# Selective-scan mixing block followed by a mixture-of-experts feed-forward layer

A Trainium2 kernel in raw Bass, and a series of changes to it. Each change is traced through the code, then its result is given.

The first phase runs four batches through projections, a short convolution, softplus step sizes and 128 scan steps, each covering two states for one block of 128 channels. `first_phase` sorts all work by an estimated time, and each engine walks its own part of that list; `grab` picks PSUM banks by those estimates. The real order comes from counting semaphores: producers increment them, and consumers and reusers of a buffer wait for a count, with `claim` doing this for PSUM banks. Banks 0 to 3 serve the scans, in pairs alternating by step, with column 0 of each pair's second bank zero before each scan. The second phase gathers tokens for 32 pairs of experts, applies gate, up and down matmuls from weight slots that the sync queue fills, and scatters the weighted sums back with accumulating DMAs.

## The inputs

The reference program's inputs, by name, type and shape:

~~~text
x: float32 [4, 512, 512]
ctx_1024: float32 [4, 512, 256]
L0_xattn_in_proj_w: float32 [512, 256]
L0_xattn_conv_w: float32 [512, 1, 4]
L0_xattn_conv_b: float32 [512]
L0_xattn_x_proj_w: float32 [48, 512]
L0_xattn_dt_proj_w: float32 [512, 16]
L0_xattn_dt_proj_b: float32 [512]
L0_xattn_A_log: float32 [512, 16]
L0_xattn_D: float32 [512]
L0_ffn_gate_w: float32 [64, 512]
L0_ffn_w_gate: float32 [64, 512, 352]
L0_ffn_w_up: float32 [64, 512, 352]
L0_ffn_w_down: float32 [64, 352, 512]
L0_ffn_sw_gate: float32 [512, 704]
L0_ffn_sw_up: float32 [512, 704]
L0_ffn_sw_down: float32 [704, 512]
~~~

## The kernel

This version passes the check below. Parts that the changes do not touch are left out, as marked.

~~~python
from contextlib import ExitStack
import math
import concourse.bass as bass
from concourse import mybir
F32 = mybir.dt.float32
BF16 = mybir.dt.bfloat16
U32 = mybir.dt.uint32
ALU = mybir.AluOpType
ACT = mybir.ActivationFunctionType
AX_X = mybir.AxisListType.X
P = 128
B, L, H = 4, 512, 512
DM, DI, NS, DR = 256, 512, 16, 16
TAPS = 4
E, K, I, CAP = 64, 6, 352, 64
IS = 704
T = B * L
EPS = 1e-5
DC = DI // P
LT = L // P
HC = H // P
NB = 2
NG = NS // NB
STEPS = NG * DC
NQ = B * STEPS
NC = B * DC
ISC = [P] * (IS // P) + [IS % P]
NI = len(ISC)
NPAIR = E // 2
THIRDS = [len(range(c, I, 3)) for c in range(3)]
RING = 5
REPS = 3
XBS = 3
BYV = 2
WARM = 44
ASLOTS = 19
RW = H + E
XMAX = 20.0
LOW = -3.0e38
LOWER = -3.3e38
def build(nc, x, ctx_1024, in_proj_w, conv_w, conv_b, x_proj_w, dt_proj_w, dt_proj_b, A_log, D,
          gate_w, w_gate, w_up, w_down, sw_gate, sw_up, sw_down, out):
    bc_dram = nc.dram_tensor("bc_rows", [B, 2 * NS, L], F32, kind="Internal").ap()
    xn_dram = nc.dram_tensor("xn_rows", [T + P, RW], F32, kind="Internal").ap()
    with ExitStack() as ctx:
        ctx.enter_context(nc.allow_non_contiguous_dma(reason="small parameter loads"))
        def sb(name, shape, dt=F32):
            return ctx.enter_context(nc.sbuf_tensor(name, shape, dt))
        def sem(name):
            return ctx.enter_context(nc.semaphore(name))
        GW, SLOT = HC * I, 3 * H
        EARLY = 10 * 1024
        SCAN = 4 * 1024 + RING * NB * L + 2 * REPS * NB * L
        ARENA = EARLY + SCAN + LT * DI + XBS * LT * H
        arena = sb("arena", [P, ARENA])
        at = [0]
        def flat(a):
            return a.rearrange("p a b -> p (a b)")
        def carve(words):
            a = arena[:, at[0]:at[0] + words]
            at[0] += words
            return a
# ... lines 63 to 73 left out
        R = [carve(NB * L).rearrange("p (n l) -> p n l", n=NB) for _ in range(RING)]
# ... lines 75 to 86 left out
        SLOTS = len(slots)
# ... lines 88 to 146 left out
        ps = ctx.enter_context(nc.psum_tensor("ps", [P, 8, 512], F32))
# ... lines 148 to 171 left out
        BANK = {}
        def grab(key, ready, hold):
            best = None
            for bank, spans in held.items():
                t = ready
                for a, z in sorted(spans):
                    if a < t + hold and t < z:
                        t = z
                if best is None or t < best[1]:
                    best = bank, t
            bank, t = best
            held[bank].append((t, t + hold))
            BANK[key] = bank
            return t
        def step_of(q):
            b, st = divmod(q, STEPS)
            half, st = divmod(st, STEPS // 2)
            return b, 2 * half + st % 2, st // 2
        def sums_by(b, c):
            return "dve" if b == 0 and c < BYV else "pool"
        def by_vector(q):
            return q % 2 == 1 or q % STEPS in (6, 14, 22)
        def first_phase():
            parts = []
            after = []
            def add(time, engine, kind, b, c=None):
                parts.append((round(time, 6), len(parts), engine, kind, b, c))
            for q in range(NQ):
                b, k, g = step_of(q)
                add(q - 1.8, "pool", "dbu", b, q)
                add(q - 1.3, "act", "dA", b, q)
                add(q, "dve", "scan", b, q)
# ... lines 204 to 216 left out
            for b in range(B):
                s0 = STEPS * b
                p0 = s0 - STEPS
                if b:
                    add(p0 + 4, "sp", "ctx_load", b)
                t = grab(("ctx", b, 0), p0 + 6.2, 0.6)
                t1 = grab(("ctx", b, 1), t, 0.6)
                add(t, "pe", "ctx", b, 0)
                add(t + 0.3, "act", "ctx", b, 0)
                add(t1, "pe", "ctx", b, 1)
                add(t1 + 0.3, "act", "ctx", b, 1)
                t = t1 + 0.6
                for k in range(DC):
                    if b == 0:
                        BANK["inproj", b, k] = 4 + k
                    else:
                        t = grab(("inproj", b, k), t, 1.4)
                    add(t, "pe", "inproj", b, k)
                    add(t + 0.4, "act", "acc", b, k)
                    add(t + 0.75, "dve", "conv", b, k)
                    t += 0.45
                t = math.ceil(t + 0.3) + 0.71
                for k in range(DC):
                    add(t + 0.01 * k, "act", "u", b, k)
                t = grab(("xdbl", b, None), t + 1.0, 1.2)
                add(t, "pe", "xdbl", b)
                add(t + 0.9, "act", "xdbl", b)
                add(t + 1.1, "sp", "bc_store", b)
                for half in range(2):
                    r = (s0 - 14.8 if b else s0 - 14) if half == 0 else s0 + 1.2
                    r = max(r, t + 1.2)
                    for h in range(2):
                        k = 2 * half + h
                        r = grab(("dt", b, k), r, 0.9)
                        add(r, "pe", "dt", b, k)
                        add(r + 0.35, "act", "xdt", b, k)
                        add(r + 0.75, "act", "exp", b, k)
                        add(r + 1.2, "act", "ln", b, k)
                        add(r + 1.75, sums_by(b, k), "c", b, k)
                        add(r + 2.35, sums_by(b, k), "sp", b, k)
                        add(r + 2.75, sums_by(b, k), "dt", b, k)
                        add(r + 3.35, sums_by(b, k), "dtu", b, k)
                        add(r + 1.75, "act", "du", b, k)
                        r += 1.7
                for c in range(LT):
                    add(s0 + 2.9 + c, "dve", "zstats", b, c)
                add(s0 + 6.9, "dve", "zaggr", b)
                add(s0 + 7.75, "act", "znorm", b)
                t = s0 + 8.71
                for k in range(DC):
                    add(t + 0.01 * k, "act", "zs", b, k)
                for k in range(DC):
                    t = grab(("zT", b, k), t + 0.4, 0.5)
                    add(t, "pe", "zT", b, k)
                    add(t + 0.25, "act", "zT", b, k)
# ... lines 272 to 359 left out
        PARTS = first_phase()
        def mine(engine):
            return [(kind, b, c) for _, _, e, kind, b, c in PARTS if e == engine]
        def step_at(b, k, g):
            return STEPS * b + STEPS // 2 * (k // 2) + 2 * g + k % 2
        def pool_weighs(q):
            return sum(not by_vector(n) for n in range(q + 1))
        def vector_weighs(q):
            return q + 1 - pool_weighs(q)
        def weighed(engine, q):
            engine.wait_ge(s["cs_odd"], vector_weighs(q)) if by_vector(q) else engine.wait_ge(s["cs_even"], pool_weighs(q))
        ITEMS = [("gate", NI - 1)] + [("up", c) for c in range(NI)] + [("down", c) for c in range(LT)]
        OVER = 28
        UPS0, DOWNS0 = (B - 1) * NI, (B - 1) * LT
        def items(q):
            lo, hi = [len(ITEMS) * min(n, OVER) // OVER for n in (q, q + 1)]
            return range(lo, hi)
        def downs(n):
            return max(0, n - NI - 1)
        def turn_of(n):
            return [q for q in range(NPAIR) if n in items(q)][0]
        def added(d):
            return turn_of(NI + 1 + d) + d + 1
        def scattered(q):
            return q + downs(items(q).stop) + 1
        PIECES = []
# ... lines 386 to 390 left out
        AT = {p: n for n, p in enumerate(PIECES)}
        def place(what, q, e):
            a = slots[AT[what, q, e] % SLOTS]
            if what == "down":
                return a.rearrange("p (c h) -> p c h", c=3)
            return a[:, 0:GW].rearrange("p (c i) -> p c i", c=HC)
        def loaded(engine, what, q, e):
            n = AT[what, q, e]
            engine.wait_ge(w_in[n % SLOTS], 16 * (n // SLOTS + (2 if n == len(PIECES) - 1 else 1)))
        block = ctx.enter_context(nc.Block())
        def softplus_sum(engine, E, kind, b, c):
            i = DC * b + c
            if i == BYV:
                engine.wait_ge(s[{"c": "c_ready", "sp": "sum_add", "dt": "dt_ready", "dtu": "dtu_ready"}[kind]], i)
            if kind == "c":
                engine.wait_ge(s["wm_ready"], i + 1)
                E.tensor_tensor(rest[c % 2], ex[c % 2], rest[c % 2], ALU.subtract).then_inc(s["c_ready"], 1)
            elif kind == "sp":
                engine.wait_ge(s["c_ready"], i + 1)
                engine.wait_ge(s["ln_ready"], i + 1)
                E.tensor_tensor(rest[c % 2], dtu[c], rest[c % 2], ALU.add).then_inc(s["sum_add"], 1)
            elif kind == "dt":
                engine.wait_ge(s["sum_add"], i + 1)
                engine.wait_ge(s["xdt_ready"], i + 1)
                E.tensor_tensor(dt[c], dt[c], rest[c % 2], ALU.add).then_inc(s["dt_ready"], 1)
            else:
                engine.wait_ge(s["dt_ready"], i + 1)
                engine.wait_ge(s["u_ready"], i + 1)
                E.tensor_tensor(dtu[c], dt[c], u[c], ALU.mult).then_inc(s["dtu_ready"], 1)
        @block.sync
        def _(sp):
            def load(dst, src, sm):
                return sp.dma_start(dst, src).then_inc(sm, 16)
            load(cin, ctx_1024[0].rearrange("(t p) d -> p t d", p=P), s["ctx_in"])
            load(raw_win, in_proj_w.rearrange("(c p) d -> p c d", p=P), s["par_in"])
            load(raw_gw, gate_w, s["par_in"])
            sp.wait_ge(s["par_in"], 16 * 9)
            for j in range(XBS):
                load(xb[j], x[j].rearrange("(t p) c -> p t c", p=P), x_in[j])
            sp.wait_ge(s["raw_set"], 1)
            load(xn_dram[T:T + P, 0:H].rearrange("(t p) c -> p t c", p=CAP),
                 zeros[:, None, :].to_broadcast([CAP, P // CAP, H]), s["init_in"])
            load(xn_dram[T:T + P, H:RW].rearrange("(t p) c -> p t c", p=CAP),
                 zeros[:, None, 0:E].to_broadcast([CAP, P // CAP, E]), s["init_in"])
            load(out[T:T + P, :].rearrange("(t p) c -> p t c", p=CAP),
                 zeros[:, None, :].to_broadcast([CAP, P // CAP, H]), s["init_in"])
            load(swg, sw_gate.rearrange("(p c) i -> p c i", c=HC), s["sw_in"])
            load(swu, sw_up.rearrange("(p c) i -> p c i", c=HC), s["sw_in"])
            load(swd[:, 0:NI - 1, :], sw_down[0:(NI - 1) * P].rearrange("(c p) h -> p c h", p=P), s["sw_in"])
            load(swd[0:IS % P, NI - 1, :], sw_down[(NI - 1) * P:IS], s["sw_in"])
# ... lines 441 to 453 left out
            for kind, b, c in mine("sp"):
# ... lines 455 to 481 left out
                elif kind == "piece":
                    if c == 0:
                        sp.wait_ge(s["zT_mm"], NC)
                        sp.wait_ge(s["duT_mm"], NC)
                        sp.wait_ge(s["bc_st"], 16 * B)
                        sp.wait_ge(s["dtu_ready"], NC)
                    elif c == 7:
                        sp.wait_ge(s["dA_done"], NQ)
# ... lines 490 to 502 left out
            sp.wait_ge(s["scat"], 16 * scattered(NPAIR - 1))
            sp.wait_ge(s["out_st"], 16 * B)
            sp.wait_ge(s["xn_st"], 16 * B)
            sp.wait_ge(s["sc_st"], 16 * B)
            sp.wait_ge(s["init_in"], 16 * 3)
        @block.tensor
        def _(pe):
            freed = {}
            def claim(bank):
                if bank < 4 and bank not in freed:
                    pe.wait_ge(s["scan_done"], NQ)
                    weighed(pe, NQ - 1)
                for sm, n in freed.get(bank, ()):
                    pe.wait_ge(sm, n)
            def transpose(dst, src, **kw):
                k = src.shape[0]
                return nc.tensor.matmul(dst, src, ident[0:k, 0:k], is_transpose=True, **kw)
            def flip(bank, cols, srcs):
                for n, a in enumerate(srcs):
                    m, k = a.shape[1], a.shape[0]
                    done = transpose(ps[0:m, bank, cols + n * k:cols + (n + 1) * k], a, start=True, stop=True)
                return done
            pe.wait_ge(s["const"], 1)
            for n in range(WARM):
                transpose(ps[:, 5, 0:P], ident[:], start=True, stop=True)
            pe.wait_ge(s["par_in"], 16 * 9)
            for m in range(2):
                flip(m, 0, [raw_win[:, c, m * P:(m + 1) * P] for c in range(DC)]).then_inc(s["pre_t"], 1)
            flip(2, 0, [raw_gw[:, c::HC] for c in range(HC)]).then_inc(s["pre_t"], 1)
            flip(3, 0, [raw_xp[:, c * P:(c + 1) * P] for c in range(DC)])
            flip(3, 400, [raw_vec]).then_inc(s["pre_t"], 1)
            flip(4, 0, [raw_dtw[:, c, :] for c in range(DC)]).then_inc(s["pre_t"], 1)
            pe.wait_ge(s["pre_ev"], 6)
            for kind, b, c in mine("pe"):
                i = DC * b + c if isinstance(c, int) else None
                bank = BANK.get((kind, b, None if kind in ("table", "logits") else c))
                if kind == "ctx":
                    if c == 0:
# ... lines 541 to 543 left out
                    freed[bank] = [(s["ctxT_ready"], 2 * b + c + 1)]
                elif kind == "inproj":
                    claim(bank)
                    pe.wait_ge(s["ctxT_ready"], 2 * b + 2)
                    for m in range(2):
                        mm = nc.tensor.matmul(ps[:, bank, :], winT[:, m, c * P:(c + 1) * P], ctxT[:, m, :],
                                              start=(m == 0), stop=(m == 1))
                    mm.then_inc(s["inproj_mm"], 1)
                    freed[bank] = [(s["conv_done"], i + 1)]
                elif kind == "xdbl":
                    claim(bank)
                    for k in range(DC):
                        pe.wait_ge(s["u_ready"], DC * b + k + 1)
                        mm = nc.tensor.matmul(ps[0:DR + 2 * NS, bank, :], xpT[:, k, :], u[k],
                                              start=(k == 0), stop=(k == DC - 1))
                    mm.then_inc(s["xdbl_mm"], 1)
                    freed[bank] = [(s["xdbl_ready"], b + 1)]
                elif kind == "dt":
                    claim(bank)
                    pe.wait_ge(s["xdbl_ready"], b + 1)
                    nc.tensor.matmul(ps[:, bank, :], dtwT[:, c * P:(c + 1) * P], xdbl[0:DR, :],
                                     start=True, stop=True).then_inc(s["dt_mm"], 1)
                    freed[bank] = [(s["xdt_ready"], i + 1)]
                elif kind == "duT":
                    pe.wait_ge(s["du_ready"], i + 1)
# ... lines 569 to 665 left out
            def tokens(q):
                j = q % 2
                pe.wait_ge(xg_in[j], 16 * (q // 2 + 1))
                if q:
                    pe.wait_ge(s["xgT_ready"], q)
                flip(0, 0, [xg[j][:, k:H:HC] for k in range(HC)]).then_inc(s["xgT_mm"], 1)
            def gate_up_mm(q):
                pe.wait_ge(s["xgT_ready"], q + 1)
                for n, what in enumerate(("gate", "up")):
                    for e in range(2):
                        loaded(pe, what, q, e)
                    if q:
                        pe.wait_ge(s["silu_ready" if n == 0 else "h_ready"], q)
                    for k in range(HC):
                        for e in range(2):
# ... lines 681 to 684 left out
            def acts(q):
                j = q % 2
                pe.wait_ge(s["h_ready"], q + 1)
                if q:
                    pe.wait_ge(s["hT_ready"], q)
                for n, m in enumerate(THIRDS):
                    transpose(ps[0:m, 1, n * P:(n + 1) * P], hh[j][:, n:I:3], start=True, stop=True)
                nc.tensor.matmul(ps[:, 1, 3 * P:4 * P], idf[:, q:q + 1].to_broadcast([P, P]), ident[:],
                                 start=True, stop=True).then_inc(s["hT_mm"], 1)
            def down_mm(q):
                j = q % 2
                pe.wait_ge(s["hT_ready"], q + 1)
                for e in range(2):
                    loaded(pe, "down", q, e)
                if q >= 2:
                    pe.wait_ge(s["ys_ready"], q - 1)
                for k, m in enumerate(THIRDS):
                    for e in range(2):
                        mm = nc.tensor.matmul(ps[64 * e:64 * e + 64, 6 + j, :], hT[j][0:m, k, 64 * e:64 * e + 64],
                                              place("down", q, e)[0:m, k, :], start=(k == 0), stop=(k == 2))
                mm.then_inc(s["y2_mm"], 1)
            def merge(q):
                j = q % 2
                pe.wait_ge(s["yw_ready"], q + 1)
                pe.wait_ge(s["same_ready"], q + 1)
                nc.tensor.matmul(ps[:, 6 + j, :], same[j], yw[j], start=True, stop=True).then_inc(s["merged_mm"], 1)
            def shared(n):
                what, c = ITEMS[n]
# ... lines 713 to 754 left out
        def _(act):
            small = [0]
            def copy(dst, src, sm):
                nc.scalar.copy(dst, src).then_inc(sm, 1)
            def step(ins, sm=None, n=None):
                if sm is None:
                    small[0] += 1
                    sm, n = s["act_small"], small[0]
                ins.then_inc(sm, 1)
                act.wait_ge(sm, n)
            def log_and_exp():
                nc.scalar.preload_act_table_set("natural_log_exp_and_others")
            def load(dst, src, sm):
                nc.scalar.dma_start(dst, src).then_inc(sm, 16)
            load(raw_xp, x_proj_w, s["par_in"])
            load(raw_dtw, dt_proj_w.rearrange("(c p) r -> p c r", p=P), s["par_in"])
            load(raw_vec[0:DC], conv_b.rearrange("(c p) -> c p", p=P), s["par_in"])
            load(raw_vec[DC:2 * DC], dt_proj_b.rearrange("(c p) -> c p", p=P), s["par_in"])
            load(raw_vec[2 * DC:3 * DC], D.rearrange("(c p) -> c p", p=P), s["par_in"])
            load(cw[:], conv_w.rearrange("(c p) o k -> p c (o k)", p=P), s["par_in"])
            load(An[:], A_log.rearrange("(c p) n -> p c n", p=P), s["par_in"])
            log_and_exp()
            act.wait_ge(s["par_in"], 16 * 9)
            nc.scalar.activation(An[:], An[:], ACT.Exp).then_inc(s["a_exp"], 1)
            nc.scalar.preload_act_table_set("silu_and_others")
            act.wait_ge(s["pre_t"], 2)
            for m in range(2):
                copy(winT[:, m, :], ps[:, m, :], s["pre_ev"])
            act.wait_ge(s["pre_t"], 3)
            copy(gwT[:], ps[:, 2, 0:HC * E].rearrange("p (c e) -> p c e", c=HC), s["pre_ev"])
            act.wait_ge(s["pre_t"], 4)
            w = DR + 2 * NS
            copy(xpT, ps[:, 3, 0:DC * w].rearrange("p (c r) -> p c r", c=DC), s["pre_ev"])
            copy(vec[:], ps[:, 3, 400:400 + 3 * DC], s["pre_ev"])
            act.wait_ge(s["pre_t"], 5)
            copy(dtwT, ps[0:DR, 4, :], s["pre_ev"])
            act.wait_ge(s["pre_ev"], 6)
            act.wait_ge(s["an_set"], 2)
            for kind, b, c in mine("act"):
                i = DC * b + c if c is not None else None
                if kind == "ctx":
                    act.wait_ge(s["ctxT_mm"], 2 * b + c + 1)
                    if b >= 1:
                        act.wait_ge(s["inproj_mm"], DC * b)
                    copy(ctxT[:, c, :], ps[:, BANK["ctx", b, c], :], s["ctxT_ready"])
                elif kind == "acc":
                    act.wait_ge(s["inproj_mm"], i + 1)
                    if b >= 1:
                        act.wait_ge(s["dtu_ready"], DC * b)
                        act.wait_ge(s["du_ready"], DC * b)
                    nc.scalar.activation(u[c], ps[:, BANK["inproj", b, c], :], ACT.Identity, bias=vec[:, c:c + 1],
                                         scale=cw[:, c, TAPS - 1:TAPS]).then_inc(s["acc_ready"], 1)
                elif kind == "u":
                    act.wait_ge(s["conv_done"], i + 1)
                    nc.scalar.activation(u[c], u[c], ACT.Silu).then_inc(s["u_ready"], 1)
                    if c == DC - 1:
                        log_and_exp()
# ... lines 812 to 817 left out
                elif kind == "xdt":
                    act.wait_ge(s["dt_mm"], i + 1)
                    if i >= 2:
                        act.wait_ge(s["c_ready"], i - 1)
                    bias = vec[:, DC + c:DC + c + 1]
                    nc.scalar.activation(ex[c % 2], ps[:, BANK["dt", b, c], :], ACT.Abs, bias=bias)\
                        .then_inc(s["abs_ready"], 1)
                    if b >= 1:
                        act.wait_ge(s["dA_done"], step_at(b - 1, c, NG - 1) + 1)
                        act.wait_ge(s["dtu_ready"], DC * (b - 1) + c + 1)
                    nc.scalar.activation(dt[c], ps[:, BANK["dt", b, c], :], ACT.Relu, bias=bias)\
                        .then_inc(s["xdt_ready"], 1)
                elif kind == "exp":
                    act.wait_ge(s["abs_ready"], i + 1)
                    nc.scalar.activation(ex[c % 2], ex[c % 2], ACT.Exp, scale=-1.0).then_inc(s["e_ready"], 1)
                    act.wait_ge(s["e_ready"], i + 1)
                    if i >= 2:
                        act.wait_ge(s["dt_ready"], i - 1)
                    nc.scalar.activation(rest[c % 2], ex[c % 2], ACT.Identity, bias=1.0).then_inc(s["w_add"], 1)
                elif kind == "ln":
                    if i == 0:
# ... lines 839 to 842 left out
                    if b >= 1:
                        act.wait_ge(s["dbu_done"], step_at(b - 1, c, NG - 1) + 1)
                    nc.scalar.activation(dtu[c], rest[c % 2], ACT.Ln).then_inc(s["ln_raw"], 1)
                    act.wait_ge(s["ln_raw"], i + 1)
                    nc.scalar.activation(rest[c % 2], rest[c % 2], ACT.Identity, bias=minus1[:])\
                        .then_inc(s["wm_ready"], 1)
                    nc.scalar.activation(dtu[c], dtu[c], ACT.Identity, bias=neg_ln1[:]).then_inc(s["ln_ready"], 1)
                elif kind == "du":
                    if i >= 2:
                        act.wait_ge(s["duT_mm"], i - 1)
                    act.wait_ge(s["u_ready"], i + 1)
                    nc.scalar.activation(du[c % 2], u[c], ACT.Copy, scale=vec[:, 2 * DC + c:2 * DC + c + 1])\
                        .then_inc(s["du_ready"], 1)
                elif kind == "dA":
                    b, k, g = step_of(c)
                    act.wait_ge(s["dt_ready"], DC * b + k + 1)
                    if c >= 2:
                        if by_vector(c - 2):
# ... lines 861 to 954 left out
                        log_and_exp()
            def evac_tokens(q):
                act.wait_ge(s["xgT_mm"], q + 1)
                if q >= 2:
                    act.wait_ge(s["eu_mm"], q - 1)
                copy(xgT[q % 2], ps[:, 0, :].rearrange("p (c t) -> p c t", c=HC), s["xgT_ready"])
            def silu(q):
                act.wait_ge(s["eg_mm"], q + 1)
                if q >= 2:
                    act.wait_ge(s["hT_mm"], q - 1)
                nc.scalar.activation(hh[q % 2], ps[:, 2, 0:I], ACT.Silu).then_inc(s["silu_ready"], 1)
            def evac_acts(q):
                act.wait_ge(s["hT_mm"], q + 1)
                if q >= 2:
                    act.wait_ge(s["y2_mm"], q - 1)
                    act.wait_ge(s["same_ready"], q - 1)
                copy(hT[q % 2], ps[:, 1, :].rearrange("p (c t) -> p c t", c=4), s["hT_ready"])
            def evac_merged(q):
                act.wait_ge(s["merged_mm"], q + 1)
                if q >= 2:
                    act.wait_ge(s["scat"], 16 * scattered(q - 2))
                copy(ys[q % 2], ps[:, 6 + q % 2, :], s["ys_ready"])
# ... lines 977 to 1008 left out
        def _(dve):
            count = [0]
            def link(ins):
                count[0] += 1
                ins.then_inc(s["dve"], 1)
                dve.wait_ge(s["dve"], count[0])
            V = nc.vector
# ... lines 1016 to 1019 left out
            dve.wait_ge(s["a_exp"], 1)
            V.tensor_scalar(An[:], An[:], -1.0, None, ALU.mult).then_inc(s["an_set"], 1)
            dve.wait_ge(s["pre_ev"], 6)
            V.memset(ps[:, 0:4, 0:1], 0.0).then_inc(s["an_set"], 1)
            dve.wait_ge(s["const"], 2)
            V.scalar_tensor_tensor(selw[:], ident[:, E:2 * E], float(P), ident[:, 0:E], ALU.mult, ALU.add)
            def variance(stats, mv, done):
                for c in range(LT):
                    a = V.bn_aggr(mv[:, c, :], stats[:, c, :])
                a.then_inc(done, 1)
            for kind, b, c in mine("dve"):
                p = b % XBS
                i = DC * b + c if c is not None else None
                if kind == "scan":
# ... lines 1034 to 1037 left out
                    V.tensor_tensor_scan(pair if by_vector(q) else flat(R[q % RING]), pair, flat(R[q % RING]), 0.0,
                                         ALU.mult, ALU.add).then_inc(s["scan_done"], 1)
                elif kind == "weigh":
                    q, n = c, c // 2
                    dve.wait_ge(s["scan_done"], q + 1)
                    dve.wait_ge(rep_in[n % REPS], 32 * (n // REPS + 1))
                    h = 2 * (q % 2)
                    link(V.tensor_tensor(R[q % RING], ps[:, h:h + 2, :], Crep[n % REPS], ALU.mult))
                    V.memset(ps[:, h + 1, 0:1], 0.0).then_inc(s["cs_odd"], 1)
                elif kind in ("c", "sp", "dt", "dtu"):
                    softplus_sum(dve, V, kind, b, c)
                elif kind == "conv":
                    dve.wait_ge(s["acc_ready"], i + 1)
                    src = ps[:, BANK["inproj", b, c], :]
                    for j in range(TAPS - 1):
                        d = TAPS - 1 - j
                        a = V.scalar_tensor_tensor(u[c][:, d:L], src[:, 0:L - d], cw[:, c, j:j + 1], u[c][:, d:L],
                                                   ALU.mult, ALU.add)
                        if j < TAPS - 2:
                            link(a)
                    a.then_inc(s["conv_done"], 1)
                elif kind == "gate":
                    dve.wait_ge(s["yT_mm"], step_at(b, c, NG - 1) + 1)
                    dve.wait_ge(s["zT_ready"], i + 1)
                    a = ps[:, 4 + c % 2, :].rearrange("p (t d) -> p t d", t=LT)
                    V.tensor_tensor(a, a, zT[:, :, c * P:(c + 1) * P], ALU.mult).then_inc(s["g_ready"], 1)
                elif kind == "x2":
                    dve.wait_ge(s["g_ready"], i + 1)
# ... lines 1066 to 1146 left out
                elif kind == "table":
                    dve.wait_ge(s["tab_mm"], LT * (b + 1))
                    src = ps[:, BANK["table", b, None], 0:E]
                    if b == 0:
                        V.tensor_copy(tab[:], src).then_inc(s["tab_set"], 1)
                    else:
                        dve.wait_ge(s["tab_set"], b)
                        V.tensor_tensor(tab[:], tab[:], src, ALU.add).then_inc(s["tab_set"], 1)
                elif kind == "ids":
                    link(V.tensor_scalar(is_odd[:], spare[:, 1:2], float(T + CAP), None, ALU.is_ge))
# ... lines 1157 to 1163 left out
            def weights(q):
                j = q % 2
                dve.wait_ge(xg_in[j], 16 * (q // 2 + 1))
                if q >= 3:
                    dve.wait_ge(s["yw_ready"], q - 2)
                for e in range(2):
                    a = V.tensor_copy(wcol[q % 3][64 * e:64 * e + 64, :],
                                      xg[j][64 * e:64 * e + 64, H + 2 * q + e:H + 2 * q + e + 1])
                a.then_inc(s["w_ready"], 1)
            def gated(q):
                dve.wait_ge(s["silu_ready"], q + 1)
                dve.wait_ge(s["eu_mm"], q + 1)
                V.tensor_tensor(hh[q % 2], hh[q % 2], ps[:, 3, 0:I], ALU.mult).then_inc(s["h_ready"], 1)
            def weighted(q):
                dve.wait_ge(s["y2_mm"], q + 1)
                dve.wait_ge(s["w_ready"], q + 1)
                if q >= 2:
                    dve.wait_ge(s["merged_mm"], q - 1)
                V.tensor_scalar(yw[q % 2], ps[:, 6 + q % 2, :], wcol[q % 3][:], None, ALU.mult).then_inc(s["yw_ready"], 1)
            def match(q):
                j = q % 2
# ... lines 1185 to 1195 left out
            def shared(n):
                what, c = ITEMS[n]
                if what == "up":
                    m = ISC[c]
                    dve.wait_ge(s["sth_ready"], UPS0 + c + 1)
                    dve.wait_ge(s["su_mm"], UPS0 + c + 1)
                    V.tensor_tensor(hs[0:m, c, :], hs[0:m, c, :], ps[0:m, 4 + c % 2, :], ALU.mult)\
                        .then_inc(s["hs_ready"], 1)
# ... lines 1204 to 1215 left out
        def _(pool):
            G = nc.gpsimd
# ... lines 1218 to 1220 left out
            G.memset(ltri[:], float(E)).then_inc(one, 1)
            pool.wait_ge(one, 1)
            G.affine_select(out=ident[:], in_=ident[:], compare_op=ALU.not_equal, fill=1.0, base=0,
                            pattern=[[-1, P]], channel_multiplier=1).then_inc(s["const"], 1)
            G.affine_select(out=ltri[:], in_=ltri[:], compare_op=ALU.is_ge, fill=0.0, base=0,
                            pattern=[[1, P]], channel_multiplier=-1)
            G.iota(iot[:, 0:E], pattern=[[1, E]], base=0, channel_multiplier=0, allow_small_or_imprecise_dtypes=True)
            G.iota(iot[:, E:2 * E], pattern=[[E, E]], base=E, channel_multiplier=0, allow_small_or_imprecise_dtypes=True)
            G.iota(pcol[:], pattern=[[1, 1]], base=0, channel_multiplier=1, allow_small_or_imprecise_dtypes=True)
            G.iota(spare[:], pattern=[[-P, 2]], base=T + P, channel_multiplier=1, allow_small_or_imprecise_dtypes=True)\
                .then_inc(one, 1)
            pool.wait_ge(one, 2)
            G.tensor_scalar(iota_b[:], iot[:, 0:E], 1.0 / E, None, ALU.mult).then_inc(s["const"], 1)
            for kind, b, c in mine("pool"):
                if kind in ("c", "sp", "dt", "dtu"):
                    softplus_sum(pool, G, kind, b, c)
                elif kind == "places":
                    pool.wait_ge(s["idx_ready"], b + 1)
                    if b >= 1:
                        pool.wait_ge(s["ohe_ready"], b)
                    G.tensor_copy(i8f[:], i8[:]).then_inc(one, 1)
                    pool.wait_ge(one, 2 + b + 1)
                    G.tensor_tensor(p8[:], p8[:], i8f[:], ALU.subtract).then_inc(s["z_ready"], 1)
                elif kind == "dbu":
                    k, n = step_of(c)[1], c // 2
                    pool.wait_ge(s["dtu_ready"], DC * b + k + 1)
                    pool.wait_ge(rep_in[n % REPS], 32 * (n // REPS + 1))
                    if c >= RING:
                        pool.wait_ge(s["yT_mm"], c - RING + 1)
                    G.tensor_tensor(R[c % RING], dtu[k][:, None, :].to_broadcast([P, NB, L]), Brep[n % REPS], ALU.mult)\
                        .then_inc(s["dbu_done"], 1)
                elif kind == "weigh":
                    n = c // 2
                    pool.wait_ge(s["scan_done"], c + 1)
                    G.tensor_tensor(R[c % RING], R[c % RING], Crep[n % REPS], ALU.mult).then_inc(s["cs_even"], 1)
            def gather(q):
                j = q % 2
                if q >= 2:
                    pool.wait_ge(s["xgT_mm"], q - 1)
                    pool.wait_ge(s["w_ready"], q - 1)
                G.indirect_dma_start(out=xg[j], out_offset=None, in_=xn_dram,
                                     in_offset=bass.IndirectOffsetOnAxis(ap=idu[:, q:q + 1], axis=0),
                                     bounds_check=T + P - 1, oob_is_err=True).then_inc(xg_in[j], 16)
            def scatter(q):
                j = q % 2
                pool.wait_ge(s["ys_ready"], q + 1)
                pool.wait_ge(s["idxs_ready"], q + 1)
                if q:
                    pool.wait_ge(s["scat"], 16 * (scattered(q) - 1))
                G.indirect_dma_start(out=out, out_offset=bass.IndirectOffsetOnAxis(ap=idxs[j][:], axis=0),
                                     in_=ys[j], in_offset=None, bounds_check=T + P - 1, oob_is_err=True,
                                     compute_op=ALU.add).then_inc(s["scat"], 16)
            def add_shared(n):
                c = ITEMS[n][1]
                pool.wait_ge(s["so_ready"], c + 1)
                pool.wait_ge(s["scat"], 16 * (added(c) - 1))
                G.dma_start(out[T - L + c * P:T - L + (c + 1) * P, :], so[c % 2], accum_op=ALU.add).then_inc(s["scat"], 16)
            pool.wait_ge(s["ids_ready"], 1)
            pool.wait_ge(s["xn_st"], 16 * B)
            pool.wait_ge(s["sc_st"], 16 * B)
            pool.wait_ge(s["init_in"], 16 * 3)
            pool.wait_ge(s["yT_mm"], NQ)
            pool.wait_ge(s["out_st"], 16 * B)
            for q in range(3):
                gather(q)
# ... lines 1286 to 1292 left out
_INS = ['x', 'ctx_1024', 'L0_xattn_in_proj_w', 'L0_xattn_conv_w', 'L0_xattn_conv_b', 'L0_xattn_x_proj_w',
        'L0_xattn_dt_proj_w', 'L0_xattn_dt_proj_b', 'L0_xattn_A_log', 'L0_xattn_D', 'L0_ffn_gate_w',
        'L0_ffn_w_gate', 'L0_ffn_w_up', 'L0_ffn_w_down', 'L0_ffn_sw_gate', 'L0_ffn_sw_up', 'L0_ffn_sw_down']
def kernel(**inputs):
# ... lines 1297 to 1301 left out
    for name in _INS:
        a = np.ascontiguousarray(inputs[name])
        arrays[f"in_{name}"] = a
        args.append(nc.dram_tensor(f"in_{name}", a.shape, mybir.dt.from_np(a.dtype), kind="ExternalInput").ap())
    out = nc.dram_tensor("out_rows", [T + P, H], F32, kind="ExternalOutput").ap()
# ... lines 1307 to 1310 left out
~~~

## The check

Each version is built for the chip and then run in the instruction-level simulator with its race detector on. The run must end, and the outputs must be finite and agree with the reference within bounds. A version can fail by a data race (a PSUM bank conflict among them), a semaphore race, a deadlock, NaN or inf, wrong values, a read of memory that it has not written, or a refusal by the build. The simulator fills memory that was never written with NaN and refuses most reads of bytes that still belong to an earlier tile.

## Change 1, to the kernel above

~~~diff
--- before.py
+++ after.py
@@ -228,7 +228,7 @@
                 t = t1 + 0.6
                 for k in range(DC):
                     if b == 0:
-                        BANK["inproj", b, k] = 4 + k
+                        BANK["inproj", b, k] = k
                     else:
                         t = grab(("inproj", b, k), t, 1.4)
                     add(t, "pe", "inproj", b, k)
@@ -424,7 +424,6 @@
             load(cin, ctx_1024[0].rearrange("(t p) d -> p t d", p=P), s["ctx_in"])
             load(raw_win, in_proj_w.rearrange("(c p) d -> p c d", p=P), s["par_in"])
             load(raw_gw, gate_w, s["par_in"])
-            sp.wait_ge(s["par_in"], 16 * 9)
             for j in range(XBS):
                 load(xb[j], x[j].rearrange("(t p) c -> p t c", p=P), x_in[j])
             sp.wait_ge(s["raw_set"], 1)
@@ -509,7 +508,7 @@
         def _(pe):
             freed = {}
             def claim(bank):
-                if bank < 4 and bank not in freed:
+                if bank < 4 and bank not in freed and b:
                     pe.wait_ge(s["scan_done"], NQ)
                     weighed(pe, NQ - 1)
                 for sm, n in freed.get(bank, ()):
@@ -552,8 +551,8 @@
                     freed[bank] = [(s["conv_done"], i + 1)]
                 elif kind == "xdbl":
                     claim(bank)
+                    pe.wait_ge(s["u_ready"], DC * (b + 1))
                     for k in range(DC):
-                        pe.wait_ge(s["u_ready"], DC * b + k + 1)
                         mm = nc.tensor.matmul(ps[0:DR + 2 * NS, bank, :], xpT[:, k, :], u[k],
                                               start=(k == 0), stop=(k == DC - 1))
                     mm.then_inc(s["xdbl_mm"], 1)
@@ -776,7 +775,6 @@
             log_and_exp()
             act.wait_ge(s["par_in"], 16 * 9)
             nc.scalar.activation(An[:], An[:], ACT.Exp).then_inc(s["a_exp"], 1)
-            nc.scalar.preload_act_table_set("silu_and_others")
             act.wait_ge(s["pre_t"], 2)
             for m in range(2):
                 copy(winT[:, m, :], ps[:, m, :], s["pre_ev"])
@@ -790,6 +788,7 @@
             copy(dtwT, ps[0:DR, 4, :], s["pre_ev"])
             act.wait_ge(s["pre_ev"], 6)
             act.wait_ge(s["an_set"], 2)
+            nc.scalar.preload_act_table_set("silu_and_others")
             for kind, b, c in mine("act"):
                 i = DC * b + c if c is not None else None
                 if kind == "ctx":
~~~

The change moves the first batch's `inproj` outputs to PSUM banks 0 to 3, lets `claim` skip its scan wait there, drops a `par_in` wait, makes `xdbl` wait for all of `u`, and moves the Silu table preload later. Two things are to be checked: whether column 0 of banks 0 to 3 is zero where the scans need it, and whether `xb` loads write only bytes free at that time.

`V.memset(ps[:, 0:4, 0:1], 0.0)` runs in setup, and the scalar queue awaits its `an_set` count before the first `ctx` copy. Batch 0's `inproj` waits for `ctxT_ready` 2, so it writes `ps[:, bank, :]`, all 512 columns, after that memset, now into banks 0 to 3. A Vector step's scan output `pair` is read back as `ps[:, h:h + 2, :]`: one scan covers two banks, 1024 elements, with a single initial 0.0. Element 512 takes its multiplier from column 0 of bank `h + 1`, and zero there separates the two states.

`V.memset(ps[:, h + 1, 0:1], 0.0)` restores that zero after a Vector weigh, which has a use only because the decay writes leave the column alone. It reaches bank 3 after step 1 and bank 1 after step 6. Scans 0, 2, 4 and 6, and scan 1, carry the first state's end into the second, scaled by an `inproj` value.

The `xb` loads fill 3 × 2,048 words per partition, the `XBS * LT * H` term of `ARENA`, and hold. Batch 0's scan states are wrong.

Verdict: it gives wrong values.

Result: the version gave wrong values.

~~~text
output 0 (4, 512, 512): relative error 8.244e-02 (under 2e-2 is asked for); farthest at (0, 70, 207): 1895.415771484375 for -21.551340103149414
~~~

## Change 2, to the kernel above

~~~diff
--- before.py
+++ after.py
@@ -227,10 +227,7 @@
                 add(t1 + 0.3, "act", "ctx", b, 1)
                 t = t1 + 0.6
                 for k in range(DC):
-                    if b == 0:
-                        BANK["inproj", b, k] = 4 + k
-                    else:
-                        t = grab(("inproj", b, k), t, 1.4)
+                    t = grab(("inproj", b, k), t, 1.4)
                     add(t, "pe", "inproj", b, k)
                     add(t + 0.4, "act", "acc", b, k)
                     add(t + 0.75, "dve", "conv", b, k)
@@ -252,10 +249,10 @@
                         add(r + 0.35, "act", "xdt", b, k)
                         add(r + 0.75, "act", "exp", b, k)
                         add(r + 1.2, "act", "ln", b, k)
-                        add(r + 1.75, sums_by(b, k), "c", b, k)
-                        add(r + 2.35, sums_by(b, k), "sp", b, k)
-                        add(r + 2.75, sums_by(b, k), "dt", b, k)
-                        add(r + 3.35, sums_by(b, k), "dtu", b, k)
+                        add(r + 1.75, "pool", "c", b, k)
+                        add(r + 2.35, "pool", "sp", b, k)
+                        add(r + 2.75, "pool", "dt", b, k)
+                        add(r + 3.35, "pool", "dtu", b, k)
                         add(r + 1.75, "act", "du", b, k)
                         r += 1.7
                 for c in range(LT):
@@ -552,8 +549,8 @@
                     freed[bank] = [(s["conv_done"], i + 1)]
                 elif kind == "xdbl":
                     claim(bank)
+                    pe.wait_ge(s["u_ready"], DC * (b + 1))
                     for k in range(DC):
-                        pe.wait_ge(s["u_ready"], DC * b + k + 1)
                         mm = nc.tensor.matmul(ps[0:DR + 2 * NS, bank, :], xpT[:, k, :], u[k],
                                               start=(k == 0), stop=(k == DC - 1))
                     mm.then_inc(s["xdbl_mm"], 1)
@@ -776,7 +773,6 @@
             log_and_exp()
             act.wait_ge(s["par_in"], 16 * 9)
             nc.scalar.activation(An[:], An[:], ACT.Exp).then_inc(s["a_exp"], 1)
-            nc.scalar.preload_act_table_set("silu_and_others")
             act.wait_ge(s["pre_t"], 2)
             for m in range(2):
                 copy(winT[:, m, :], ps[:, m, :], s["pre_ev"])
@@ -790,6 +786,7 @@
             copy(dtwT, ps[0:DR, 4, :], s["pre_ev"])
             act.wait_ge(s["pre_ev"], 6)
             act.wait_ge(s["an_set"], 2)
+            nc.scalar.preload_act_table_set("silu_and_others")
             for kind, b, c in mine("act"):
                 i = DC * b + c if c is not None else None
                 if kind == "ctx":
@@ -1044,8 +1041,6 @@
                     h = 2 * (q % 2)
                     link(V.tensor_tensor(R[q % RING], ps[:, h:h + 2, :], Crep[n % REPS], ALU.mult))
                     V.memset(ps[:, h + 1, 0:1], 0.0).then_inc(s["cs_odd"], 1)
-                elif kind in ("c", "sp", "dt", "dtu"):
-                    softplus_sum(dve, V, kind, b, c)
                 elif kind == "conv":
                     dve.wait_ge(s["acc_ready"], i + 1)
                     src = ps[:, BANK["inproj", b, c], :]
~~~

The change takes batch 0's `inproj` banks from `grab`, puts all softplus sums on Pool, gathers the `u_ready` waits of `xdbl`, and moves the Silu table preload later. Two things are to be checked: whether each bank that `grab` gives batch 0 is free of its earlier user when `inproj` writes it, and whether Pool's program order lets every wait in `softplus_sum` be met.

`inproj` calls `claim(bank)` before its first matmul, and `claim` waits on what the bank's previous entry stored in `freed`. After `ctx` that is `ctxT_ready`, raised by the evacuating copy. After `inproj` it is `conv_done`, and `conv` follows `acc` through `acc_ready`, so both readers are done. A bank given to two `k` makes the later one wait for the earlier one's `conv_done`, which needs only `inproj` entries already issued. A bank below 4 would park PE on `scan_done` 128; the same `grab` serves batch 0's `ctx` and `dt` and the `inproj` of batches 1 to 3, which the scans need, in a kernel that finishes, so the scans' four banks stay out of its reach there.

Pool's sums stand at `r + 1.75`, `2.35`, `2.75` and `3.35`, and the next `k` starts at least 1.7 later, so all four of `i` 0 precede those of `i` 1. The second half starts from 1.2 against -14 for the first. At `i == BYV` Pool awaits 2 on counts that its own two earlier groups raised. Scalar entries for `i` below 2 skip their Pool waits through `if i >= 2` and `if b >= 1`, so `wm_ready`, `ln_ready` and `xdt_ready` arrive, and `dbu` at -1.8 comes behind both groups.

Verdict: it passes the check.

Result: the version passed the check.

## Change 3, on top of change 2

~~~diff
--- before.py
+++ after.py
@@ -31,8 +31,6 @@
 RING = 5
 REPS = 3
 XBS = 3
-BYV = 2
-WARM = 44
 ASLOTS = 19
 RW = H + E
 XMAX = 20.0
@@ -187,8 +185,6 @@
             b, st = divmod(q, STEPS)
             half, st = divmod(st, STEPS // 2)
             return b, 2 * half + st % 2, st // 2
-        def sums_by(b, c):
-            return "dve" if b == 0 and c < BYV else "pool"
         def by_vector(q):
             return q % 2 == 1 or q % STEPS in (6, 14, 22)
         def first_phase():
@@ -395,33 +391,20 @@
             n = AT[what, q, e]
             engine.wait_ge(w_in[n % SLOTS], 16 * (n // SLOTS + (2 if n == len(PIECES) - 1 else 1)))
         block = ctx.enter_context(nc.Block())
-        def softplus_sum(engine, E, kind, b, c):
-            i = DC * b + c
-            if i == BYV:
-                engine.wait_ge(s[{"c": "c_ready", "sp": "sum_add", "dt": "dt_ready", "dtu": "dtu_ready"}[kind]], i)
-            if kind == "c":
-                engine.wait_ge(s["wm_ready"], i + 1)
-                E.tensor_tensor(rest[c % 2], ex[c % 2], rest[c % 2], ALU.subtract).then_inc(s["c_ready"], 1)
-            elif kind == "sp":
-                engine.wait_ge(s["c_ready"], i + 1)
-                engine.wait_ge(s["ln_ready"], i + 1)
-                E.tensor_tensor(rest[c % 2], dtu[c], rest[c % 2], ALU.add).then_inc(s["sum_add"], 1)
-            elif kind == "dt":
-                engine.wait_ge(s["sum_add"], i + 1)
-                engine.wait_ge(s["xdt_ready"], i + 1)
-                E.tensor_tensor(dt[c], dt[c], rest[c % 2], ALU.add).then_inc(s["dt_ready"], 1)
-            else:
-                engine.wait_ge(s["dt_ready"], i + 1)
-                engine.wait_ge(s["u_ready"], i + 1)
-                E.tensor_tensor(dtu[c], dt[c], u[c], ALU.mult).then_inc(s["dtu_ready"], 1)
         @block.sync
         def _(sp):
             def load(dst, src, sm):
                 return sp.dma_start(dst, src).then_inc(sm, 16)
             load(cin, ctx_1024[0].rearrange("(t p) d -> p t d", p=P), s["ctx_in"])
             load(raw_win, in_proj_w.rearrange("(c p) d -> p c d", p=P), s["par_in"])
+            load(raw_xp, x_proj_w, s["par_in"])
+            load(raw_dtw, dt_proj_w.rearrange("(c p) r -> p c r", p=P), s["par_in"])
+            load(raw_vec[0:DC], conv_b.rearrange("(c p) -> c p", p=P), s["par_in"])
+            load(raw_vec[DC:2 * DC], dt_proj_b.rearrange("(c p) -> c p", p=P), s["par_in"])
+            load(raw_vec[2 * DC:3 * DC], D.rearrange("(c p) -> c p", p=P), s["par_in"])
+            load(cw[:], conv_w.rearrange("(c p) o k -> p c (o k)", p=P), s["par_in"])
+            load(An[:], A_log.rearrange("(c p) n -> p c n", p=P), s["par_in"])
             load(raw_gw, gate_w, s["par_in"])
-            sp.wait_ge(s["par_in"], 16 * 9)
             for j in range(XBS):
                 load(xb[j], x[j].rearrange("(t p) c -> p t c", p=P), x_in[j])
             sp.wait_ge(s["raw_set"], 1)
@@ -520,8 +503,6 @@
                     done = transpose(ps[0:m, bank, cols + n * k:cols + (n + 1) * k], a, start=True, stop=True)
                 return done
             pe.wait_ge(s["const"], 1)
-            for n in range(WARM):
-                transpose(ps[:, 5, 0:P], ident[:], start=True, stop=True)
             pe.wait_ge(s["par_in"], 16 * 9)
             for m in range(2):
                 flip(m, 0, [raw_win[:, c, m * P:(m + 1) * P] for c in range(DC)]).then_inc(s["pre_t"], 1)
@@ -761,15 +742,6 @@
                 act.wait_ge(sm, n)
             def log_and_exp():
                 nc.scalar.preload_act_table_set("natural_log_exp_and_others")
-            def load(dst, src, sm):
-                nc.scalar.dma_start(dst, src).then_inc(sm, 16)
-            load(raw_xp, x_proj_w, s["par_in"])
-            load(raw_dtw, dt_proj_w.rearrange("(c p) r -> p c r", p=P), s["par_in"])
-            load(raw_vec[0:DC], conv_b.rearrange("(c p) -> c p", p=P), s["par_in"])
-            load(raw_vec[DC:2 * DC], dt_proj_b.rearrange("(c p) -> c p", p=P), s["par_in"])
-            load(raw_vec[2 * DC:3 * DC], D.rearrange("(c p) -> c p", p=P), s["par_in"])
-            load(cw[:], conv_w.rearrange("(c p) o k -> p c (o k)", p=P), s["par_in"])
-            load(An[:], A_log.rearrange("(c p) n -> p c n", p=P), s["par_in"])
             log_and_exp()
             act.wait_ge(s["par_in"], 16 * 9)
             nc.scalar.activation(An[:], An[:], ACT.Exp).then_inc(s["a_exp"], 1)
@@ -786,7 +758,6 @@
             copy(dtwT, ps[0:DR, 4, :], s["pre_ev"])
             act.wait_ge(s["pre_ev"], 6)
             act.wait_ge(s["an_set"], 2)
-            nc.scalar.preload_act_table_set("silu_and_others")
             for kind, b, c in mine("act"):
                 i = DC * b + c if c is not None else None
                 if kind == "ctx":
@@ -1227,8 +1198,20 @@
             pool.wait_ge(one, 2)
             G.tensor_scalar(iota_b[:], iot[:, 0:E], 1.0 / E, None, ALU.mult).then_inc(s["const"], 1)
             for kind, b, c in mine("pool"):
-                if kind in ("c", "sp", "dt", "dtu"):
-                    softplus_sum(pool, G, kind, b, c)
+                i = DC * b + c if kind in ("c", "sp", "dt", "dtu") else None
+                if kind == "c":
+                    pool.wait_ge(s["wm_ready"], i + 1)
+                    a = rest[c % 2]
+                    G.tensor_tensor(a, ex[c % 2], a, ALU.subtract).then_inc(s["c_ready"], 1)
+                elif kind == "sp":
+                    pool.wait_ge(s["c_ready"], i + 1)
+                    pool.wait_ge(s["ln_ready"], i + 1)
+                    a = rest[c % 2]
+                    G.tensor_tensor(a, dtu[c], a, ALU.add).then_inc(s["sum_add"], 1)
+                elif kind == "dt":
+                    pool.wait_ge(s["sum_add"], i + 1)
+                    pool.wait_ge(s["xdt_ready"], i + 1)
+                    G.tensor_tensor(dt[c], dt[c], rest[c % 2], ALU.add).then_inc(s["dt_ready"], 1)
                 elif kind == "places":
                     pool.wait_ge(s["idx_ready"], b + 1)
                     if b >= 1:
@@ -1236,6 +1219,10 @@
                     G.tensor_copy(i8f[:], i8[:]).then_inc(one, 1)
                     pool.wait_ge(one, 2 + b + 1)
                     G.tensor_tensor(p8[:], p8[:], i8f[:], ALU.subtract).then_inc(s["z_ready"], 1)
+                elif kind == "dtu":
+                    pool.wait_ge(s["dt_ready"], i + 1)
+                    pool.wait_ge(s["u_ready"], i + 1)
+                    G.tensor_tensor(dtu[c], dt[c], u[c], ALU.mult).then_inc(s["dtu_ready"], 1)
                 elif kind == "dbu":
                     k, n = step_of(c)[1], c // 2
                     pool.wait_ge(s["dtu_ready"], DC * b + k + 1)
~~~

The change moves seven parameter loads to the sync queue, drops its `par_in` wait, the warm-up transposes and the explicit Silu table preload, and writes the softplus sums inline on Pool. Two things are to be checked: whether the Silu table is active when the first `u` activation runs, and whether `par_in` reaches `16 * 9` only once all nine parameter loads have landed.

`log_and_exp()` selects the logarithm and exponential set before `An` is exponentiated. The setup copies, the `ctx` copies and the `acc` entries use Copy and Identity, which the Trainium skill's page on ScalarE activation LUTs lists in every set. The first `u` entry asks for `ACT.Silu`. That page also says that a compiler back-end pass puts a table load before every activation that needs one. The removed preload decided when the load is paid for, so `u` still runs with its own table; the `u` entries of batches 1 to 3 already come after `log_and_exp()` with no Silu preload printed for them.

`par_in` is raised by `raw_win`, the seven moved loads and `raw_gw`: nine loads of 16, 144 in all. The waiters on the tensor and scalar queues ask for `16 * 9`, the full total. A load's full 16 is reached only once all its data has landed, so 144 cannot be reached while any of the nine is missing. The `xb` loads behind the dropped wait share no byte with those nine, since that wait did not cover their readers.

The inline sums keep the waits of `softplus_sum` on `wm_ready`, `c_ready`, `ln_ready`, `sum_add`, `xdt_ready`, `dt_ready` and `u_ready`. In the version it starts from, Pool already issues every sum, so the wait at `i == BYV` asked Pool only for its own earlier counts.

Verdict: it passes the check.

Result: the version passed the check.

## Change 4, to the kernel above

~~~diff
--- before.py
+++ after.py
@@ -552,8 +552,8 @@
                     freed[bank] = [(s["conv_done"], i + 1)]
                 elif kind == "xdbl":
                     claim(bank)
+                    pe.wait_ge(s["u_ready"], DC * (b + 1))
                     for k in range(DC):
-                        pe.wait_ge(s["u_ready"], DC * b + k + 1)
                         mm = nc.tensor.matmul(ps[0:DR + 2 * NS, bank, :], xpT[:, k, :], u[k],
                                               start=(k == 0), stop=(k == DC - 1))
                     mm.then_inc(s["xdbl_mm"], 1)
@@ -776,7 +776,6 @@
             log_and_exp()
             act.wait_ge(s["par_in"], 16 * 9)
             nc.scalar.activation(An[:], An[:], ACT.Exp).then_inc(s["a_exp"], 1)
-            nc.scalar.preload_act_table_set("silu_and_others")
             act.wait_ge(s["pre_t"], 2)
             for m in range(2):
                 copy(winT[:, m, :], ps[:, m, :], s["pre_ev"])
@@ -790,6 +789,7 @@
             copy(dtwT, ps[0:DR, 4, :], s["pre_ev"])
             act.wait_ge(s["pre_ev"], 6)
             act.wait_ge(s["an_set"], 2)
+            nc.scalar.preload_act_table_set("silu_and_others")
             for kind, b, c in mine("act"):
                 i = DC * b + c if c is not None else None
                 if kind == "ctx":
~~~

The change makes `xdbl` wait once for all of a batch's `u_ready` counts before its matmuls, and moves the Silu table preload from before the setup copies to after them. Two things are to be checked: whether `u_ready` can reach `DC * (b + 1)` without any work that waits for `xdbl_mm`, and whether the Silu table is active when the first `u` activation runs.

`u` entries wait for `conv_done`, `conv` waits for `acc_ready`, and `acc` waits for `inproj_mm`. All four `inproj` entries of a batch stand before its `xdbl` in the tensor list, whose time is at least 0.97 after the last `u` entry. For later batches `acc` also awaits `dtu_ready` and `du_ready` at `DC * b`, the previous batch's counts. None of these needs this batch's `xdbl_mm`. The old loop's last wait was `DC * b + 3 + 1`, the same number as `DC * (b + 1)`, and only the last matmul raises `xdbl_mm`. Three matmuls start later, and no signal moves in between.

The preload now follows six setup copies. The Trainium skill's ScalarE page on activation LUTs puts copy and identity in every set, so those copies, the `ctx` copies and the Identity of `acc` run under either set. Batch 0's `u` entries stand near -22, while its `exp` entries start from `r` of -14 and its first `dA` is at -1.3. `log_and_exp()` inside the `u` branch comes after `c == DC - 1`. The Silu set is the active one at the first `u`.

Verdict: it passes the check.

Result: the version passed the check.

## Change 5, on top of change 4

~~~diff
--- before.py
+++ after.py
@@ -1044,8 +1044,6 @@
                     h = 2 * (q % 2)
                     link(V.tensor_tensor(R[q % RING], ps[:, h:h + 2, :], Crep[n % REPS], ALU.mult))
                     V.memset(ps[:, h + 1, 0:1], 0.0).then_inc(s["cs_odd"], 1)
-                elif kind in ("c", "sp", "dt", "dtu"):
-                    softplus_sum(dve, V, kind, b, c)
                 elif kind == "conv":
                     dve.wait_ge(s["acc_ready"], i + 1)
                     src = ps[:, BANK["inproj", b, c], :]
~~~

The change deletes the Vector loop's branch that calls `softplus_sum` for the kinds `c`, `sp`, `dt` and `dtu`. Two things are to be checked: whether every entry that `sums_by` places in `mine("dve")` is still carried out by some branch, and whether the counts that Pool awaits at `i == BYV` on `c_ready`, `sum_add`, `dt_ready` and `dtu_ready` are reached.

`sums_by(b, c)` returns `"dve"` for batch 0 with `c` below `BYV`, which is 2. Eight entries, four kinds for `i` 0 and 1, therefore sit in `mine("dve")` and not in `mine("pool")`. The deleted `elif` is where the Vector loop carried them out, so it now passes over them. Pool calls `softplus_sum` from `i` 2 on.

At `i == BYV` Pool would await 2 on `c_ready`, `sum_add`, `dt_ready` and `dtu_ready`, and all four stand at 0. Pool stops before that. Its `dbu` for step 0 is placed at -1.8, ahead of `c` for `i` 2 at 1.2 + 1.75 or later, and it waits for `dtu_ready` 1. That count is raised inside `softplus_sum`, whose remaining calls are behind this `dbu` on the same queue.

The scalar queue meets `dA` for step 0 at -1.3 and waits for `dt_ready` 1, raised by the same skipped sums. Decay and input terms of step 0 are both missing, so the scan chain cannot start and every engine that depends on it stays parked.

Verdict: it deadlocks.

Result: the version deadlocked.

~~~text
DeadlockException: Deadlock detected!
simulate(): machine quiescent with 44 timeline(s) still parked — deadlock:
  core 0 I-4805: parked on SemWait { wait: SyncWait { sync_type: semaphore, id: 133, ant_name: Some("dt_ready"), wait_mode: sem_ge_imm, wait_value: Some(1), wait_reg: None }, receive_overhead_ns: 8 }
  core 0 I-4806: parked on DeviceAcquire { device: Engine { engine: Activation, component: WAIT_STAGE }, role: OTHER, parts: DeviceParts { mask: 65535, mode: 0 } }
  core 0 I-4808: parked on DeviceAcquire { device: Engine { engine: Activation, component: WAIT_STAGE }, role: OTHER, parts: DeviceParts { mask: 65535, mode: 0 } }
  core 0 I-4809: parked on DeviceAcquire { device: Engine { engine: Activation, component: WAIT_STAGE }, role: OTHER, parts: DeviceParts { mask: 65535, mode: 0 } }
[cut]
~~~

## Change 6, to the kernel above

~~~diff
--- before.py
+++ after.py
@@ -1044,8 +1044,6 @@
                     h = 2 * (q % 2)
                     link(V.tensor_tensor(R[q % RING], ps[:, h:h + 2, :], Crep[n % REPS], ALU.mult))
                     V.memset(ps[:, h + 1, 0:1], 0.0).then_inc(s["cs_odd"], 1)
-                elif kind in ("c", "sp", "dt", "dtu"):
-                    softplus_sum(dve, V, kind, b, c)
                 elif kind == "conv":
                     dve.wait_ge(s["acc_ready"], i + 1)
                     src = ps[:, BANK["inproj", b, c], :]
~~~

The change removes from the Vector engine's schedule loop the two lines that hand `c`, `sp`, `dt` and `dtu` entries to `softplus_sum`. Two things are to be checked: whether `dt_ready` and `dtu_ready` reach the counts that the first `dA` and `dbu` entries await, and whether each sum that `first_phase` assigns through `sums_by` has an engine that issues it.

`step_of(0)` gives batch 0, `k` 0, group 0. The first `dA`, at -1.3 on the scalar queue, therefore waits for `dt_ready` 1, and the first `dbu`, at -1.8 on Pool, waits for `dtu_ready` 1. Both counts are raised in `softplus_sum`, by its `dt` and `dtu` cases. `c` of `i` 2, the first sum in Pool's list, stands at 2.95 or later, behind that `dbu`. So the only calls left that raise `dtu_ready` are on the queue that is waiting for it.

`first_phase` adds each sum under `sums_by(b, k)`, which names `"dve"` for batch 0's `k` 0 and 1. `mine("pool")` filters by engine and leaves these eight entries out. On Vector the two removed lines issued them; the loop now steps past them and emits nothing, so no engine computes the first two `dt[c]` and `dtu[c]`.

The scalar queue parks at `dt_ready` 0 and Pool at `dtu_ready` 0. Scan 0 has neither its decay nor its input, and the tensor work fed by the scans stops with it.

Verdict: it deadlocks.

Result: the version deadlocked.

~~~text
DeadlockException: Deadlock detected!
simulate(): machine quiescent with 44 timeline(s) still parked — deadlock:
  core 0 I-4817: parked on SemWait { wait: SyncWait { sync_type: semaphore, id: 133, ant_name: Some("dt_ready"), wait_mode: sem_ge_imm, wait_value: Some(1), wait_reg: None }, receive_overhead_ns: 8 }
  core 0 I-4818: parked on DeviceAcquire { device: Engine { engine: Activation, component: WAIT_STAGE }, role: OTHER, parts: DeviceParts { mask: 65535, mode: 0 } }
  core 0 I-4820: parked on DeviceAcquire { device: Engine { engine: Activation, component: WAIT_STAGE }, role: OTHER, parts: DeviceParts { mask: 65535, mode: 0 } }
  core 0 I-4821: parked on DeviceAcquire { device: Engine { engine: Activation, component: WAIT_STAGE }, role: OTHER, parts: DeviceParts { mask: 65535, mode: 0 } }
[cut]
~~~

## Change 7, on top of change 3

~~~diff
--- before.py
+++ after.py
@@ -742,9 +742,19 @@
                 act.wait_ge(sm, n)
             def log_and_exp():
                 nc.scalar.preload_act_table_set("natural_log_exp_and_others")
+            def load(dst, src, sm):
+                nc.scalar.dma_start(dst, src).then_inc(sm, 16)
+            load(raw_xp, x_proj_w, s["par_in"])
+            load(raw_dtw, dt_proj_w.rearrange("(c p) r -> p c r", p=P), s["par_in"])
+            load(raw_vec[0:DC], conv_b.rearrange("(c p) -> c p", p=P), s["par_in"])
+            load(raw_vec[DC:2 * DC], dt_proj_b.rearrange("(c p) -> c p", p=P), s["par_in"])
+            load(raw_vec[2 * DC:3 * DC], D.rearrange("(c p) -> c p", p=P), s["par_in"])
+            load(cw[:], conv_w.rearrange("(c p) o k -> p c (o k)", p=P), s["par_in"])
+            load(An[:], A_log.rearrange("(c p) n -> p c n", p=P), s["par_in"])
             log_and_exp()
             act.wait_ge(s["par_in"], 16 * 9)
             nc.scalar.activation(An[:], An[:], ACT.Exp).then_inc(s["a_exp"], 1)
+            nc.scalar.preload_act_table_set("silu_and_others")
             act.wait_ge(s["pre_t"], 2)
             for m in range(2):
                 copy(winT[:, m, :], ps[:, m, :], s["pre_ev"])
~~~

The change adds seven parameter loads to the scalar queue, while the sync queue's loads of the same buffers stay, and adds a Silu table preload after the `An` exponential. Two things are to be checked: whether `par_in` at `16 * 9` means that every buffer its waiters read has landed, and whether no load into `An` is in flight once `An` is being exponentiated.

`par_in` is now raised by sixteen loads: nine on the sync queue (`raw_win`, seven parameters, `raw_gw`) and the same seven parameters on the scalar queue. The total is 256, yet the waits ask for `16 * 9`, 144. Any mix of increments can fill 144, so it does not show that `raw_gw` or any other buffer has landed.

`load(raw_xp, x_proj_w, s["par_in"])` stands on both queues, and neither issues a wait before it. The Trainium skill's DMA page says that only a completion semaphore orders two DMAs; different queues give no order. Two writes to the same bytes of `raw_xp` are thus unordered. It is the first duplicated load on each queue, so the race detector meets this buffer first. Both writes carry the same bytes, so that pair alone would not harm a chip.

`An` is a second fault, and a real one: the scalar engine exponentiates it in place at 144, while the other copy of `A_log` can still be in flight and overwrite the result. That happens later than the `raw_xp` pair, which already breaks the check.

Verdict: it fails with a data race.

Result: the version failed with a data race.

~~~text
RaceCondition: Single-core race (core 0)
WRITE(xnT) without proper synchronization with prior op WRITE(xnT) that updates par_in to 16, but this WRITE only waited on par_in >= 0. Both are SDMA packets (numbered per (queue, engine) ring, over the whole run, in the order their producers registered them): prior is packets on HWDGE queue of Activation (qActDynamicHW) engines 0,1,2,3,4,5,6,7,8,9,10,11,12,13,14,15 (#0 on engine 0); current is packets on HWDGE queue of SP (qSPDynamicHW) engines 0,1,2,3,4,5,6,7,8,9,10,11,12,13,14,15 (#2 on engine 0): different DMA queues, and nothing but a waited semaphore orders packets across queues. Remedy [cut]
[cut]
~~~
